# A change to a kernel

A Trainium2 kernel in Tile for eight cores. Each change is traced through the code before it is run; then its result is given, and at the end why.

## The inputs

From the reference program:

~~~python
kernel_name = 'mk_adaln_d1_jaxref_r8_506a92'
~~~

The reference program's inputs, by name, type and shape, before any split over the cores:

~~~text
L0_attn_x: bfloat16 [4, 512, 128]
L0_attn_wq: bfloat16 [128, 1024]
L0_attn_wk: bfloat16 [128, 256]
L0_attn_wv: bfloat16 [128, 256]
L0_attn_wr: bfloat16 [128, 64]
L0_attn_wo: bfloat16 [1024, 128]
L0_ffn_w_router: bfloat16 [128, 8]
L0_ffn_w_up: bfloat16 [7, 128, 512]
L0_ffn_w_gate: bfloat16 [7, 128, 512]
L0_ffn_w_down: bfloat16 [7, 512, 128]
L0_ffn_ws_up: bfloat16 [128, 512]
L0_ffn_ws_gate: bfloat16 [128, 512]
L0_ffn_ws_down: bfloat16 [512, 128]
L0_c: bfloat16 [4, 128]
L0_wmod: bfloat16 [128, 768]
~~~

## The kernel

This version passes the check below. Parts that the changes do not touch are left out, as marked.

~~~python
import math
from contextlib import ExitStack
import numpy as np
import concourse.bass as bass
from concourse import mybir
from concourse.kernels import custom_comms
DT = mybir.dt
F32, F16, BF16, F32R = DT.float32, DT.float16, DT.bfloat16, DT.float32r
ACT = mybir.ActivationFunctionType
ALU = mybir.AluOpType
AX = mybir.AxisListType
MAGIC = 12582912.0
TWO_PI = 6.283185
BIGM = 16384.0
def input_shard_spec():
    return {
        "L0_attn_x": (("core_a", "core_b"), None, None),
        "L0_attn_wq": (None, "hbm"),
        "L0_attn_wk": (None, "hbm"),
        "L0_attn_wv": (None, "hbm"),
        "L0_attn_wr": (None, "hbm"),
        "L0_attn_wo": ("hbm", None),
        "L0_c": (("core_a", "core_b"), None),
    }
def kernel(tc, ins, outs):
# ... lines 26 to 37 left out
    c32[:, 133] = MAGIC
    c16 = np.zeros((128, 384), np.float16)
    c16[:, 0:128] = np.eye(128)
    c16[:, 128:256] = np.triu(np.ones((128, 128)), 1)
    c16[:, 256:384] = 1.0
    csel = np.zeros((16, 8, 128), np.float32)
    for hl in range(2):
        for t in range(4):
            for s in range(2):
                csel[8 * hl + 4 * s + t, 4 * hl + t, 64 * s : 64 * s + 64] = 1.0
    csel_d = nc.inline_tensor(csel.reshape(16, 1024), name="cseltab")
    c32_d = nc.inline_tensor(c32, name="c32tab")
    c16_d = nc.inline_tensor(c16, name="c16tab")
    with ExitStack() as es:
        cst = es.enter_context(tc.sbuf_pool(name="cst", bufs=1))
        dram = es.enter_context(tc.tile_pool(name="dram", bufs=1, space=bass.MemoryType.DRAM))
        psW = es.enter_context(tc.psum_pool(name="psW", bufs=1))
        at = es.enter_context(ExitStack())
        psS = at.enter_context(tc.psum_pool(name="psS", bufs=3))
        psR = at.enter_context(tc.psum_pool(name="psR", bufs=2))
        psO = at.enter_context(tc.psum_pool(name="psO", bufs=2))
        pid = nc.sync.partition_id()
        g = pid % 2
        vid = nc.vector.partition_id()
        gv = vid % 2
        def ps(pool, tag, shape=(128, 512), dt=F32):
            return pool.tile(list(shape), dt, name=tag, tag=tag)
        xb = cst.tile([128, 4, 128], BF16, name="xb")
        nc.sync.dma_start(out=xb[:], in_=x_in[0].rearrange("(t p) e -> p t e", p=128))
        cc = cst.tile([128, 1], BF16, name="cc")
        nc.scalar.dma_start(out=cc[:], in_=ins["L0_c"][:, :].rearrange("o e -> e o"))
        wmod = cst.tile([128, 768], BF16, name="wmod")
        nc.scalar.dma_start(out=wmod[:], in_=ins["L0_wmod"][:, :])
        k32 = cst.tile([128, 136], F32, name="k32")
        nc.sync.dma_start(out=k32[:], in_=c32_d[:, 0:136])
        wrs = cst.tile([128, 32], BF16, name="wrs")
        nc.sync.dma_start(out=wrs[:], in_=ins["L0_attn_wr"][:, :])
        k16 = cst.tile([128, 384], F16, name="k16")
        nc.sync.dma_start(out=k16[:], in_=c16_d[:, :])
        wqs = cst.tile([128, 512], BF16, name="wqs")
        nc.sync.dma_start(out=wqs[:], in_=ins["L0_attn_wq"][:, :])
        wks = cst.tile([128, 128], BF16, name="wks")
        nc.sync.dma_start(out=wks[:], in_=ins["L0_attn_wk"][:, :])
        wvs = cst.tile([128, 128], BF16, name="wvs")
        nc.sync.dma_start(out=wvs[:], in_=ins["L0_attn_wv"][:, :])
        wos = cst.tile([128, 8, 128], BF16, name="wos")
# ... lines 84 to 86 left out
        xh = cst.tile([128, 2, 128], BF16, name="xh")
        nc.sync.dma_start(
            out=xh[:],
            in_=x_in[0, bass.ds(g * 256, 256), :].rearrange("(t p) e -> p t e", p=128),
        )
        wu = cst.tile([128, 8, 512], BF16, name="wu")
        wg = cst.tile([128, 8, 512], BF16, name="wg")
        wd = cst.tile([128, 8, 4, 128], BF16, name="wd")
        wrt = cst.tile([128, 8], BF16, name="wrt")
        id32 = k32[:, 0:128]
# ... lines 97 to 105 left out
        modc = cst.tile([128, 6], F32, name="modc")
        opc = cst.tile([128, 6], F32, name="opc")
        gab = cst.tile([128, 2, 128], F32, name="gab")
        mrow = cst.tile([128, 2, 128], F32, name="mrow")
        recv = cst.tile([128, 8, 256], F32, name="recv")
        def layernorm(wk1, src, nt, tag):
            st = wk1.tile([128, nt, 6], F32, name=tag + "st")
            mv = wk1.tile([128, nt, 2], F32, name=tag + "mv")
            sd = wk1.tile([128, nt], F32, name=tag + "sd")
            rs = wk1.tile([128, nt], F32, name=tag + "rs")
            nm = wk1.tile([128, nt], F32, name=tag + "nm")
            xn = wk1.tile([128, nt, 128], F32, name=tag + "xn")
# ... lines 118 to 132 left out
        def transpose_mod(wk1, pt, xn, nt, ica, isa, tag, wkh=None):
# ... lines 134 to 136 left out
            h32 = wk1.tile([128, n], F32, name=tag + "h32")
            hh = (wkh or wk1).tile([128, n], F16, name=tag + "hh")
            hl = (wkh or wk1).tile([128, n], F16, name=tag + "hl")
# ... lines 140 to 148 left out
        if True:
# ... lines 150 to 155 left out
            for i in range(2):
                qkt_ = wkA.tile([128, 2, 4, 512], F32R, name=f"qkt{i}")
                nc.gpsimd.memset(qkt_[64:128].bitcast(F32), 0.0)
                qktt.append(qkt_)
            ec = wk1.tile([128, 1], F32, name="ec")
# ... lines 161 to 163 left out
            rc = wk1.tile([128, 1], F32, name="rc")
            nc.vector.reciprocal(out=rc[:], in_=ec[:])
            sc = wk1.tile([128, 1], F32, name="sc")
            nc.vector.tensor_tensor(out=sc[:], in0=rc[:], in1=cc[:], op=ALU.mult)
            sc2 = wkA.tile([128, 2], F16, name="sc2")
            nc.vector.tensor_copy(out=sc2[:, 0:1], in_=sc[:])
            nc.vector.tensor_tensor(out=sc2[:, 1:2], in0=sc[:], in1=sc2[:, 0:1], op=ALU.subtract)
            pm = ps(psR, "pr")
            for j in range(6):
                nc.tensor.matmul(
                    out=pm[:, 2 * j : 2 * j + 2], lhsT=wmod[:, j * 128 : (j + 1) * 128], rhs=sc2[:],
                    start=True, stop=True,
                )
            mod2 = wk1.tile([128, 6, 2], F32, name="mod2")
# ... lines 178 to 180 left out
            _, hh, hl = transpose_mod(wk1, ps(psO, "po"), xn, 4, 1, 0, "a", wkA)
            pl = ps(psR, "pr")
# ... lines 183 to 188 left out
            lg = wk1.tile([128, 4, 8, 4], F32, name="lg")
            nc.vector.tensor_copy(out=lg[:].rearrange("p t h n -> p (t h n)"), in_=pl[:, 0:128])
            m1 = wk1.tile([128, 4, 8], F32, name="m1")
            m2 = wk1.tile([128, 4, 8], F32, name="m2")
            qmt = wk1.tile([128, 4, 8, 2, 5], F16, name="qmt")
# ... lines 194 to 199 left out
            lg2 = wk1.tile([128, 4, 8, 4], F32, name="lg2")
# ... lines 201 to 208 left out
            mem = wk1.tile([128, 4, 8, 4], F16, name="mem")
            nc.vector.tensor_tensor(out=mem[:], in0=qmt[:, :, :, 0, 0:4], in1=qmt[:, :, :, 1, 0:4], op=ALU.add)
            pc = ps(psR, "pr")
# ... lines 212 to 217 left out
            ppt = wk1.tile([128, 4, 8, 2], F16, name="ppt")
            sm = wk1.tile([128, 32, 2, 4], F32, name="sm")
# ... lines 220 to 228 left out
            wkd = wk1.tile([128, 2, 2, 4, 32], BF16, name="wkd")
# ... lines 230 to 233 left out
            wqd = wkA.tile([128, 4, 2, 2, 2, 32], BF16, name="wqd")
            def dup_wq(p):
                for lh in range(2):
                    nc.gpsimd.tensor_copy(
                        out=wqd[:, p, lh],
                        in_=wqs[:].rearrange("p (h l f) -> p h l f", l=2, f=32)[:, 2 * p : 2 * p + 2, lh, :]
                        .unsqueeze(2).to_broadcast([128, 2, 2, 32]),
                    )
            dup_wq(0)
            ppb = wk1.tile([128, 4, 4, 4, 32], F16, name="ppb")
            def spread_pos(p, eng):
                src = ppt[:].rearrange("p t h s -> p t (h s)")[:, :, 4 * p : 4 * p + 4]
                eng(out=ppb[:, p], in_=src.unsqueeze(3).to_broadcast([128, 4, 4, 32]))
            spread_pos(0, nc.vector.tensor_copy)
            for p in range(1, 4):
                spread_pos(p, nc.gpsimd.tensor_copy)
            for p in range(1, 4):
                dup_wq(p)
            pmk = ps(psR, "pr")
            for t in range(4):
                nc.tensor.matmul(
                    out=pmk[0:80, t * 128 : (t + 1) * 128],
                    lhsT=qmt[:, t].rearrange("p h s c -> p (h s c)"), rhs=id16, start=True, stop=True,
                )
            qkm = wk1.tile([80, 2, 512], F32, name="qkm")
# ... lines 259 to 262 left out
            mk_d = dram.tile([80, 2, 512], F32, name="mk_d")
            nc.sync.dma_start(out=mk_d[:], in_=qkm[:])
            kk = wkA.tile([128, 2, 2, 512], F32, name="kk")
            def project_k(kv):
                for lh in range(2):
                    pk = ps(psO, "po")
                    for i, hx in enumerate((hh, hl)):
                        nc.tensor.matmul(
                            out=pk[:], lhsT=wkd[:, kv, lh].rearrange("p r f -> p (r f)"), rhs=hx[:],
                            start=(i == 0), stop=(i == 1),
                        )
                    nc.scalar.copy(out=kk[:, kv, lh, :], in_=pk[:])
            project_k(0)
            cs = wkA.tile([128, 4, 2, 512], F32, name="cs")
            def angles(p):
                pa = ps(psS, "sc")
                for t in range(4):
                    nc.tensor.matmul(
                        out=pa[:, t * 128 : (t + 1) * 128],
                        lhsT=ppb[:, p, t].rearrange("p a f -> p (a f)"), rhs=id16, start=True, stop=True,
                    )
                a1 = wk1.tile([128, 512], F32, name="a1", bufs=2)
                if p == 0:
                    nc.vector.tensor_scalar(
                        out=a1[:], in0=pa[:], scalar1=theta, scalar2=MAGIC, op0=ALU.mult, op1=ALU.add
                    )
                    nc.vector.tensor_scalar(out=a1[:], in0=a1[:], scalar1=MAGIC, scalar2=None, op0=ALU.subtract)
                else:
                    nc.scalar.activation(out=a1[:], in_=pa[:], func=ACT.Identity, scale=theta, bias=magc)
                    nc.gpsimd.tensor_scalar(out=a1[:], in0=a1[:], scalar1=MAGIC, scalar2=None, op0=ALU.subtract)
                w, aw = cs[:, p, 1, :], cs[:, p, 0, :]
                nc.vector.scalar_tensor_tensor(
                    out=w, in0=pa[:], scalar=theta, in1=a1[:], op0=ALU.mult, op1=ALU.subtract
                )
                nc.scalar.activation(out=aw, in_=w, func=ACT.Abs)
                nc.scalar.activation(out=w, in_=w, func=ACT.Sin, scale=TWO_PI)
                nc.scalar.activation(out=aw, in_=aw, func=ACT.Sin, scale=-TWO_PI, bias=halfpi)
            angles(0)
            def rope_proj(p):
                pq = [ps(psR, "pr") for _ in range(2)]
                for lh in range(2):
                    for i, hx in enumerate((hh, hl)):
                        nc.tensor.matmul(
                            out=pq[lh][:], lhsT=wqd[:, p, lh].rearrange("p a b f -> p (a b f)"), rhs=hx[:],
                            start=(i == 0), stop=(i == 1),
                        )
                return pq
            def rope(p, pq):
                kv = p // 2
                C, S = cs[:, p, 0, :], cs[:, p, 1, :]
                stg = rq.tile([128, 2, 2, 512], F32R, name="stg", bufs=1)
                klo, khi = kk[:, kv, 0, :], kk[:, kv, 1, :]
                tk = [rq.tile([128, 512], F32, name=f"tk{i}", bufs=1) for i in range(2)]
                tq = [rq.tile([128, 512], F32, name=f"tq{i}", bufs=1) for i in range(2)]
                nc.gpsimd.tensor_tensor(out=tk[0][:], in0=khi, in1=C, op=ALU.mult)
                nc.gpsimd.tensor_tensor(out=tk[1][:], in0=klo, in1=S, op=ALU.mult)
                nc.gpsimd.tensor_tensor(out=stg[:, 1, 1, :], in0=tk[0][:], in1=tk[1][:], op=ALU.add)
                for dst, a_, b_, c_, d_, op_ in (
                    (stg[:, 0, 0, :], pq[0][:], C, pq[1][:], S, ALU.subtract),
                    (stg[:, 0, 1, :], pq[1][:], C, pq[0][:], S, ALU.add),
                    (stg[:, 1, 0, :], klo, C, khi, S, ALU.subtract),
                ):
                    nc.vector.tensor_tensor(out=tq[0][:], in0=a_, in1=b_, op=ALU.mult)
                    nc.vector.tensor_tensor(out=tq[1][:], in0=c_, in1=d_, op=ALU.mult)
                    nc.vector.tensor_tensor(out=dst, in0=tq[0][:], in1=tq[1][:], op=op_)
                qkt = qktt[p % 2]
                for r in range(4):
                    for lh in range(2):
                        nc.sync.dma_start(
                            out=qkt[32 * lh : 32 * lh + 32, :, r, :].bitcast(F32),
                            in_=stg[32 * r : 32 * r + 32, :, lh, :].bitcast(F32),
                        )
                    if r == 0:
                        nc.sync.dma_start(
                            out=qkt[64:69].bitcast(F32),
                            in_=mk_d[20 * p : 20 * p + 20].rearrange("(r c) a n -> c a r n", c=5),
                        )
            rope(0, rope_proj(0))
# ... lines 341 to 343 left out
            vv = [wkA.tile([128, 4, 2, 128], F32R, name=f"vv{s}") for s in range(2)]
            vone = wk1.tile([128, 8, 64], F32, name="vone")
            nc.gpsimd.memset(vone[:], 0.0)
            nc.gpsimd.memset(vone[:, :, 0:1], 1.0)
            for s in range(2):
                nc.gpsimd.tensor_copy(
                    out=vv[s][:].rearrange("p t k c -> p (t k) c")[:, :, 64 - 64 * s : 128 - 64 * s], in_=vone[:]
                )
            pv = ps(psR, "pr")
            for t in range(4):
                for i, hx in enumerate((hh, hl)):
                    nc.tensor.matmul(
                        out=pv[:, t * 128 : (t + 1) * 128], lhsT=hx[:, t * 128 : (t + 1) * 128], rhs=wvs[:],
                        start=(i == 0), stop=(i == 1),
                    )
# ... lines 359 to 363 left out
            wdif = wkA.tile([128, 4, 8], F32, name="wdif")
            nc.vector.tensor_tensor(out=wdif[:], in0=m2[:], in1=m1[:], op=ALU.subtract)
            late = wkA.tile([128, 1], F32, name="late")
            nc.vector.tensor_scalar(out=late[:], in0=cs[:, 3, 0, 0:1], scalar1=0.0, scalar2=None, op0=ALU.mult)
            pre.close()
            rp = at.enter_context(tc.sbuf_pool(name="rp", bufs=2))
            wor = wkA.tile([128, 8, 128], F32R, name="wor")
            ww = wkA.tile([128, 8, 2, 4], F32, name="ww")
            wsum = wkA.tile([128, 4, 8], F32, name="wsum")
            selr = wkA.tile([16, 8, 128], F32R, name="selr")
            nc.sync.dma_start(out=selr[:].rearrange("p a b -> p (a b)").bitcast(F32), in_=csel_d[:, :])
            QB = [0, 512, 1024, 1536, 2048]
            CHUNKS = (((0, 0),), ((0, 1), (0, 3)), ((1, 0),), ((1, 1), (1, 3)), ((0, 2), (1, 2)))
            base = {}
            for ci, ch in enumerate(CHUNKS):
                o = QB[ci]
                for t_, jb in ch:
                    base[t_, jb] = o
                    o += 512 - 128 * jb
            PVORDER = [(0, 0), (0, 1), (0, 3), (1, 0), (1, 1), (1, 3), (0, 2), (1, 2)]
            pw = ps(psW, "pw")
            Ps, Ys = {}, {}
            BATCH = ((0, 2), (2, 4), (4, 6), (6, 7), (7, 8))
            bof = {h: bi for bi, (h0, h1) in enumerate(BATCH) for h in range(h0, h1)}
            den = [rp.tile([8 * (h1 - h0), 128], F32, name=f"den{bi}", bufs=1) for bi, (h0, h1) in enumerate(BATCH)]
            wrow = [wkA.tile([8 * (h1 - h0), 128], F32, name=f"wr{bi}") for bi, (h0, h1) in enumerate(BATCH)]
            coef = [
                rp.tile([8 * (h1 - h0), 128], F32R, name=f"coef{bi}", bufs=1) for bi, (h0, h1) in enumerate(BATCH)
            ]
            def view(P, o0, step, cnt):
                v = P[:].rearrange("p (a b) -> p a b", b=128)
                i0, k = o0 // 128, step // 128
                return v[:, i0 : i0 + k * (cnt - 1) + 1 : k, :]
            def mask_diag(P, o0, step, cnt):
                blk = view(P, o0, step, cnt)
                nc.gpsimd.affine_select(
                    out=blk, in_=blk, compare_op=ALU.is_ge, fill=0.0, base=0,
                    pattern=[[0, cnt], [1, 128]], channel_multiplier=-1,
                )
            def qk(u, ci):
                p, r = divmod(u, 4)
                s = r % 2
                if ci == 0:
                    Ps[u] = rp.tile([128, 2560], F32R, name="P", bufs=3)
                P = Ps[u]
                qt = qktt[p % 2]
                sp = ps(psS, "sc")
                o = 0
                for t_, jb in CHUNKS[ci]:
                    n = 512 - 128 * jb
                    nc.tensor.matmul(
                        out=sp[:, o : o + n], lhsT=qt[:, 1, r - s + t_, jb * 128 : jb * 128 + 128],
                        rhs=qt[:, 0, r, jb * 128 : 512], start=True, stop=True,
                    )
                    o += n
                nc.scalar.activation(out=P[:, QB[ci] : QB[ci] + 512], in_=sp[:], func=ACT.Exp, scale=0.125)
                if ci == 3:
                    mask_diag(P, 0, 512, 4)
                    mask_diag(P, 896, 1024, 2)
                elif ci == 4:
                    mask_diag(P, 2048, 256, 2)
            pos_ = {}
            def pvm(u, lo, hi):
                p, r = divmod(u, 4)
                s, kv = r % 2, p // 2
                if lo == 0:
                    pos_[u] = ps(psO, "po")
                po, P = pos_[u], Ps[u]
                for i in range(lo, hi):
                    v, jb = PVORDER[i]
                    n = 512 - 128 * jb
                    c0 = base[v, jb]
                    nc.tensor.matmul(
                        out=po[:, jb * 128 : 512], lhsT=vv[s][:, jb, kv, :], rhs=P[:, c0 : c0 + n],
                        start=(i == 0), stop=(i == 7),
                    )
            def evac(u):
                p, r = divmod(u, 4)
                h, s = 2 * p + r // 2, r % 2
                po = pos_.pop(u)
                Ps.pop(u)
                Y = rp.tile([128, 512], F32, name=f"Y{s}", bufs=4)
                Ys[h, s] = Y
                bi = bof[h]
                row = 8 * (h - BATCH[bi][0]) + 4 * s
                if s == 0:
                    nc.scalar.copy(out=Y[0:65], in_=po[0:65])
                else:
                    nc.vector.tensor_copy(out=Y[:], in_=po[:])
                nc.gpsimd.dma_start(
                    out=den[bi][row : row + 4, :],
                    in_=Y[64 - 64 * s : 65 - 64 * s, :].rearrange("o (t c) -> o t c", t=4),
                )
            def batch_coef(bi):
                nc.vector.reciprocal(out=den[bi][:], in_=den[bi][:])
                nc.vector.tensor_tensor(out=coef[bi][:], in0=den[bi][:], in1=wrow[bi][:], op=ALU.mult)
            def post(h):
                bi = bof[h]
                nr = 8 * (BATCH[bi][1] - BATCH[bi][0])
                cb = ps(psR, "pr")
                for t in range(4):
                    nc.tensor.matmul(
                        out=cb[:, t * 128 : (t + 1) * 128], lhsT=selr[0:nr, 4 * (h - BATCH[bi][0]) + t, :],
                        rhs=coef[bi][:], start=True, stop=True,
                    )
                yT = rp.tile([128, 512], F32R, name="yT")
                for s in range(2):
                    sl = slice(64 * s, 64 * s + 64)
                    nc.vector.tensor_tensor(out=yT[sl], in0=Ys[h, s][sl], in1=cb[sl], op=ALU.mult)
                return yT
            def wo_mm(h, yT):
                for t in range(4):
                    nc.tensor.matmul(
                        out=pw[:, t * 128 : (t + 1) * 128], lhsT=yT[:, t * 128 : (t + 1) * 128],
                        rhs=wor[:, h, :], start=(h == 0 and t == 0), stop=(h == 7), skip_group_check=True,
                    )
            nc.gpsimd.tensor_copy(out=wor[:], in_=wos[:])
            nc.scalar.activation(out=wdif[:], in_=wdif[:], func=ACT.Exp, bias=late[:])
            nc.vector.tensor_scalar(out=wsum[:], in0=wdif[:], scalar1=1.0, scalar2=None, op0=ALU.add)
            nc.vector.reciprocal(out=ww[:, :, 0, :], in_=wsum[:].rearrange("p t h -> p h t"))
            nc.vector.tensor_tensor(
                out=ww[:, :, 1, :], in0=wdif[:].rearrange("p t h -> p h t"), in1=ww[:, :, 0, :], op=ALU.mult
            )
            pend = []
            with tc.manual_schedule(
                engines={mybir.EngineType.PE, mybir.EngineType.Activation, mybir.EngineType.SP}
            ):
                for u in range(17):
                    if u % 4 == 0 and u < 12:
                        rope(u // 4 + 1, rope_proj(u // 4 + 1))
                    if u == 1:
                        pwr = ps(psR, "pr")
                        for bi, (h0, h1) in enumerate(BATCH):
                            nc.tensor.matmul(
                                out=pwr[0 : 8 * (h1 - h0), 0:128],
                                lhsT=ww[:, h0:h1].rearrange("p h s t -> p (h s t)"), rhs=id32,
                                start=True, stop=True,
                            )
                            nc.vector.tensor_copy(out=wrow[bi][:], in_=pwr[0 : 8 * (h1 - h0), 0:128])
                            if bi < 4:
                                pwr = ps(psR, "pr")
                    for ci in range(5):
                        if u < 16:
                            qk(u, ci)
                        if u > 0 and ci > 0:
                            pvm(u - 1, 2 * (ci - 1), 2 * ci)
                    if u > 0:
                        evac(u - 1)
                    for bi, (h0, h1) in enumerate(BATCH):
                        if u == 2 * h1 + 2 and u < 16:
                            batch_coef(bi)
                        for h in range(h0, h1):
                            if u == 2 * h1 + 2 + (h - h0) and u < 16:
                                pend.append((h, post(h)))
                    if len(pend) > 1 or (pend and u == 15):
                        h, y = pend.pop(0)
                        wo_mm(h, y)
                    if u == 16:
                        for bi in (2, 3, 4):
                            h0, h1 = BATCH[bi]
                            if 2 * h1 + 2 >= 16:
                                batch_coef(bi)
                            for h in range(h0, h1):
                                if 2 * h1 + 2 + (h - h0) >= 16:
                                    pend.append((h, post(h)))
                                if len(pend) > 1:
                                    wo_mm(*pend.pop(0))
                        while pend:
                            wo_mm(*pend.pop(0))
                    if u == 3:
                        nc.sync.dma_start(out=wrt[:], in_=ins["L0_ffn_w_router"][:, :])
                        nc.sync.dma_start(out=wg[:, 7, :], in_=ins["L0_ffn_ws_gate"][:, :])
                        nc.sync.dma_start(out=wu[:, 7, :], in_=ins["L0_ffn_ws_up"][:, :])
                    if u in (5, 6, 7):
                        e0, e1 = ((0, 2), (2, 5), (5, 7))[u - 5]
                        nc.sync.dma_start(
                            out=wg[:, e0:e1, :], in_=ins["L0_ffn_w_gate"][e0:e1].rearrange("e d h -> d e h")
                        )
                        nc.sync.dma_start(
                            out=wu[:, e0:e1, :], in_=ins["L0_ffn_w_up"][e0:e1].rearrange("e d h -> d e h")
                        )
                    if u in (9, 10, 11, 12):
                        for e in range(2 * (u - 9), 2 * (u - 9) + 2):
                            src = ins["L0_ffn_w_down"][e] if e < 7 else ins["L0_ffn_ws_down"][:, :]
                            nc.sync.dma_start(out=wd[:, e], in_=src.rearrange("(c p) e -> p c e", p=128))
                    if u == 8:
                        pg = ps(psR, "pr")
                        scb = rp.tile([128, 2, 128], F16, name="scb", bufs=1)
                        for i in range(2):
                            nc.vector.tensor_scalar(
                                out=scb[:, i, :], in0=one16, scalar1=sc2[:, i : i + 1], scalar2=None, op0=ALU.mult
                            )
                        for j, col in enumerate((2, 5, 4, 3)):
# ... lines 557 to 561 left out
                        gsg = rp.tile([128, 256], F32, name="gsg", bufs=1)
                        gmx = rp.tile([128, 256], F32, name="gmx", bufs=1)
# ... lines 564 to 574 left out
                        nc.vector.tensor_scalar(
                            out=mrow[:, 0, :], in0=pg[:, 256:384], scalar1=1.0, scalar2=None, op0=ALU.add
                        )
                        nc.vector.tensor_copy(out=mrow[:, 1, :], in_=pg[:, 384:512])
                    if u == 10:
                        part = rq.tile([128, 8, 256], F32, name="part", tag="stg")
                        nc.gpsimd.memset(part[:], 0.0)
            nc.vector.tensor_copy(
                out=part[:, bass.ds((vid // 2) * 2 + (1 - gv), 1), :].rearrange("p o c -> p (o c)"),
                in_=pw[:, bass.ds((1 - gv) * 256, 256)],
            )
            with tc.collective(replica_groups=[list(range(8))], shared_outs=[recv[:]], sems=1) as cx:
                (rsem,) = cx.sems
                inc = cx.remote_dma_broadcast_einops(recv[:], part[:], remote_sem=rsem, rearrange="R p S f -> S p R f")
                cx.wait_inc(rsem, inc, acquire=[recv[:]])
        x1 = cst.tile([128, 2, 128], F32, name="x1")
        nc.vector.tensor_tensor(
            out=x1[:].rearrange("p t e -> p (t e)"), in0=pw[:, bass.ds(gv * 256, 256)],
            in1=recv[:, bass.ds((vid // 2) * 2 + (1 - gv), 1), :].rearrange("p o c -> p (o c)"), op=ALU.add,
        )
        at.close()
        wk1 = es.enter_context(tc.sbuf_pool(name="wk2", bufs=1))
        psF = es.enter_context(tc.psum_pool(name="psF", bufs=7))
        nc.vector.tensor_tensor(
            out=x1[:], in0=x1[:], in1=gab[:, 0:1, :].to_broadcast([128, 2, 128]), op=ALU.mult
# ... lines 600 to 603 left out
        h2b = wk1.tile([128, 256], BF16, name="h2b")
        nc.vector.tensor_copy(out=h2b[:], in_=h2[:])
        ht = wk1.tile([128, 2, 128], F32, name="ht")
        htb = wk1.tile([128, 2, 128], BF16, name="htb")
# ... lines 608 to 613 left out
        idb = wk1.tile([128, 128], BF16, name="idb")
        nc.gpsimd.tensor_copy(out=idb[:], in_=id16)
        pr = ps(psF, "f")
# ... lines 617 to 622 left out
        rl = wk1.tile([128, 2, 8], F32, name="rl")
        nc.vector.tensor_copy(out=rl[:].rearrange("p t e -> p (t e)"), in_=pr[:, 0:16])
        rm = wk1.tile([128, 2], F32, name="rm")
        nc.vector.tensor_reduce(out=rm[:], in_=rl[:], op=ALU.max, axis=AX.X)
        rmb = rm[:].unsqueeze(2).to_broadcast([128, 2, 8])
        sel = wk1.tile([128, 2, 8], BF16, name="sel")
        rd = wk1.tile([128, 2, 8], F32, name="rd")
        nc.vector.tensor_tensor(out=sel[:], in0=rl[:], in1=rmb, op=ALU.is_equal)
        dsel = wk1.tile([128, 2, 7, 128], BF16, name="dsel")
# ... lines 632 to 637 left out
        wgt = wk1.tile([128, 2, 8], F32, name="wgt")
        rsum = wk1.tile([128, 2], F32, name="rsum")
        def gate_up(srcs, tag):
            acts = []
            for c2 in range(2):
# ... lines 643 to 651 left out
                sg = wk1.tile([128, 512], BF16, name=f"sg{tag}{c2}")
                nc.scalar.activation(out=sg[:], in_=pgt[:], func=ACT.Silu)
                pa = wk1.tile([128, 512], BF16, name=f"pa{tag}{c2}")
# ... lines 655 to 657 left out
        with tc.manual_schedule(engines={mybir.EngineType.Activation}):
# ... lines 659 to 666 left out
            hm = wk1.tile([128, 7, 256], BF16, name="hm")
# ... lines 668 to 688 left out
        acc = wk1.tile([128, 2, 128], F32, name="acc")
        ob = wk1.tile([128, 2, 128], BF16, name="ob")
        allo = wk1.tile([128, 2, 8, 128], BF16, name="allo")
# ... lines 692 to 721 left out
~~~

## The check

Each version is built for the chip and then run in the instruction-level simulator with its race detector on. The run must end, and the outputs must be finite and agree with the reference within bounds. A version can fail by a data race, a semaphore race, a deadlock, NaN or inf, wrong values, a read of memory that it has not written, or a refusal by the build. The simulator fills memory that was never written with NaN and refuses most reads of bytes that still belong to an earlier tile. Tile gives a tile its slot at its first write; tiles of one tag take their slots in the order in which the code first writes them, while other ready work may be reordered; a deadlock over slots is found when the kernel is built. The race detector takes semaphore waits and drains, with what follows from them, as order. Queue order serves between TensorE's matmuls and transposes, except in the row-tile case below; on another engine it does not order a compute instruction's write after an earlier compute instruction's read, whatever the distance. It also counts as data races, when nothing orders them, two engines on one PSUM bank and 32-partition quadrant, reads included; two matmuls from different row tiles of one tiling mode into one bank and quadrant; and two Pool instructions in which different Q7 cores both read or both write the same 16 partitions, the cores being counted from each operand's start partition. A wait on an engine's compute instruction covers its earlier compute instructions. Most reads of SBUF or PSUM bytes last written under another tensor's name are refused, padding included.

## Change 1, to the kernel above

~~~diff
--- before.py
+++ after.py
@@ -40,21 +40,15 @@
     c16[:, 0:128] = np.eye(128)
     c16[:, 128:256] = np.triu(np.ones((128, 128)), 1)
     c16[:, 256:384] = 1.0
-    csel = np.zeros((16, 8, 128), np.float32)
-    for hl in range(2):
-        for t in range(4):
-            for s in range(2):
-                csel[8 * hl + 4 * s + t, 4 * hl + t, 64 * s : 64 * s + 64] = 1.0
-    csel_d = nc.inline_tensor(csel.reshape(16, 1024), name="cseltab")
     c32_d = nc.inline_tensor(c32, name="c32tab")
     c16_d = nc.inline_tensor(c16, name="c16tab")
     with ExitStack() as es:
         cst = es.enter_context(tc.sbuf_pool(name="cst", bufs=1))
         dram = es.enter_context(tc.tile_pool(name="dram", bufs=1, space=bass.MemoryType.DRAM))
-        psW = es.enter_context(tc.psum_pool(name="psW", bufs=1))
         at = es.enter_context(ExitStack())
+        psW = at.enter_context(tc.psum_pool(name="psW", bufs=1))
         psS = at.enter_context(tc.psum_pool(name="psS", bufs=3))
-        psR = at.enter_context(tc.psum_pool(name="psR", bufs=2))
+        psR = at.enter_context(tc.psum_pool(name="psR", bufs=1))
         psO = at.enter_context(tc.psum_pool(name="psO", bufs=2))
         pid = nc.sync.partition_id()
         g = pid % 2
@@ -93,6 +87,16 @@
         wg = cst.tile([128, 8, 512], BF16, name="wg")
         wd = cst.tile([128, 8, 4, 128], BF16, name="wd")
         wrt = cst.tile([128, 8], BF16, name="wrt")
+        nc.sync.dma_start(out=wrt[:], in_=ins["L0_ffn_w_router"][:, :])
+        nc.sync.dma_start(out=wg[:, 7, :], in_=ins["L0_ffn_ws_gate"][:, :])
+        nc.sync.dma_start(out=wu[:, 7, :], in_=ins["L0_ffn_ws_up"][:, :])
+        for e0, e1 in ((0, 4), (4, 7)):
+            nc.sync.dma_start(out=wg[:, e0:e1, :], in_=ins["L0_ffn_w_gate"][e0:e1].rearrange("e d h -> d e h"))
+            nc.sync.dma_start(out=wu[:, e0:e1, :], in_=ins["L0_ffn_w_up"][e0:e1].rearrange("e d h -> d e h"))
+        def load_wd():
+            for e in range(8):
+                src = ins["L0_ffn_w_down"][e] if e < 7 else ins["L0_ffn_ws_down"][:, :]
+                nc.sync.dma_start(out=wd[:, e], in_=src.rearrange("(c p) e -> p c e", p=128))
         id32 = k32[:, 0:128]
         theta = k32[:, 128:129]
         kma = k32[:, 129:130]
@@ -168,7 +172,7 @@
             sc2 = wkA.tile([128, 2], F16, name="sc2")
             nc.vector.tensor_copy(out=sc2[:, 0:1], in_=sc[:])
             nc.vector.tensor_tensor(out=sc2[:, 1:2], in0=sc[:], in1=sc2[:, 0:1], op=ALU.subtract)
-            pm = ps(psR, "pr")
+            pm = ps(psO, "po")
             for j in range(6):
                 nc.tensor.matmul(
                     out=pm[:, 2 * j : 2 * j + 2], lhsT=wmod[:, j * 128 : (j + 1) * 128], rhs=sc2[:],
@@ -249,7 +253,7 @@
                 spread_pos(p, nc.gpsimd.tensor_copy)
             for p in range(1, 4):
                 dup_wq(p)
-            pmk = ps(psR, "pr")
+            pmk = ps(psS, "sc")
             for t in range(4):
                 nc.tensor.matmul(
                     out=pmk[0:80, t * 128 : (t + 1) * 128],
@@ -298,46 +302,72 @@
                 nc.scalar.activation(out=w, in_=w, func=ACT.Sin, scale=TWO_PI)
                 nc.scalar.activation(out=aw, in_=aw, func=ACT.Sin, scale=-TWO_PI, bias=halfpi)
             angles(0)
-            def rope_proj(p):
-                pq = [ps(psR, "pr") for _ in range(2)]
+            def rope_tiles():
+                return rq.tile([128, 2, 2, 512], F32R, name="stg", bufs=1)
+            def rope_proj(p, dst, c0, n):
                 for lh in range(2):
                     for i, hx in enumerate((hh, hl)):
                         nc.tensor.matmul(
-                            out=pq[lh][:], lhsT=wqd[:, p, lh].rearrange("p a b f -> p (a b f)"), rhs=hx[:],
-                            start=(i == 0), stop=(i == 1),
+                            out=dst[:, lh, 0:n], lhsT=wqd[:, p, lh].rearrange("p a b f -> p (a b f)"),
+                            rhs=hx[:, c0 : c0 + n], start=(i == 0), stop=(i == 1),
                         )
-                return pq
-            def rope(p, pq):
+            def rope_q(p, stg, pq, c0, n):
+                C, S = cs[:, p, 0, c0 : c0 + n], cs[:, p, 1, c0 : c0 + n]
+                ta = rq.tile([128, 2, n], F32, name=f"ta{n}", bufs=1)
+                tb = rq.tile([128, 2, n], F32, name=f"tb{n}", bufs=1)
+                q = stg[:, 0, :, c0 : c0 + n]
+                for lh in range(2):
+                    nc.vector.tensor_tensor(out=tb[:, lh, :], in0=pq[:, 1 - lh, 0:n], in1=S, op=ALU.mult)
+                if n == 512:
+                    for lh in range(2):
+                        nc.vector.tensor_tensor(out=ta[:, lh, :], in0=pq[:, lh, 0:n], in1=C, op=ALU.mult)
+                else:
+                    nc.vector.tensor_tensor(
+                        out=ta[:], in0=pq[:, :, 0:n], in1=C.unsqueeze(1).to_broadcast([128, 2, n]), op=ALU.mult
+                    )
+                nc.vector.tensor_tensor(out=q[:, 0, :], in0=ta[:, 0, :], in1=tb[:, 0, :], op=ALU.subtract)
+                nc.vector.tensor_tensor(out=q[:, 1, :], in0=ta[:, 1, :], in1=tb[:, 1, :], op=ALU.add)
+            tk = [rq.tile([128, 512], F32, name=f"tk{i}", bufs=1) for i in range(4)]
+            def kparts(p):
                 kv = p // 2
-                C, S = cs[:, p, 0, :], cs[:, p, 1, :]
-                stg = rq.tile([128, 2, 2, 512], F32R, name="stg", bufs=1)
-                klo, khi = kk[:, kv, 0, :], kk[:, kv, 1, :]
-                tk = [rq.tile([128, 512], F32, name=f"tk{i}", bufs=1) for i in range(2)]
-                tq = [rq.tile([128, 512], F32, name=f"tq{i}", bufs=1) for i in range(2)]
-                nc.gpsimd.tensor_tensor(out=tk[0][:], in0=khi, in1=C, op=ALU.mult)
-                nc.gpsimd.tensor_tensor(out=tk[1][:], in0=klo, in1=S, op=ALU.mult)
-                nc.gpsimd.tensor_tensor(out=stg[:, 1, 1, :], in0=tk[0][:], in1=tk[1][:], op=ALU.add)
-                for dst, a_, b_, c_, d_, op_ in (
-                    (stg[:, 0, 0, :], pq[0][:], C, pq[1][:], S, ALU.subtract),
-                    (stg[:, 0, 1, :], pq[1][:], C, pq[0][:], S, ALU.add),
-                    (stg[:, 1, 0, :], klo, C, khi, S, ALU.subtract),
-                ):
-                    nc.vector.tensor_tensor(out=tq[0][:], in0=a_, in1=b_, op=ALU.mult)
-                    nc.vector.tensor_tensor(out=tq[1][:], in0=c_, in1=d_, op=ALU.mult)
-                    nc.vector.tensor_tensor(out=dst, in0=tq[0][:], in1=tq[1][:], op=op_)
+                return kk[:, kv, 0, :], kk[:, kv, 1, :], cs[:, p, 0, :], cs[:, p, 1, :]
+            def rope_k_pool(p, stg, i):
+                klo, khi, C, S = kparts(p)
+                if i == 0:
+                    nc.gpsimd.tensor_tensor(out=tk[0][:], in0=khi, in1=S, op=ALU.mult)
+                elif i == 1:
+                    nc.gpsimd.tensor_tensor(out=tk[1][:], in0=klo, in1=S, op=ALU.mult)
+                elif i == 2:
+                    nc.gpsimd.tensor_tensor(out=tk[2][:], in0=khi, in1=C, op=ALU.mult)
+                else:
+                    nc.gpsimd.tensor_tensor(out=stg[:, 1, 1, :], in0=tk[1][:], in1=tk[2][:], op=ALU.add)
+            def rope_k_dve(p, stg):
+                klo, khi, C, S = kparts(p)
+                nc.vector.tensor_tensor(out=tk[3][:], in0=klo, in1=C, op=ALU.mult)
+                nc.vector.tensor_tensor(out=stg[:, 1, 0, :], in0=tk[3][:], in1=tk[0][:], op=ALU.subtract)
+            def rope_mask(p):
+                nc.sync.dma_start(
+                    out=qktt[p % 2][64:69].bitcast(F32),
+                    in_=mk_d[20 * p : 20 * p + 20].rearrange("(r c) a n -> c a r n", c=5),
+                )
+            def rope_dma(p, stg, rs):
                 qkt = qktt[p % 2]
-                for r in range(4):
+                for r in rs:
                     for lh in range(2):
                         nc.sync.dma_start(
                             out=qkt[32 * lh : 32 * lh + 32, :, r, :].bitcast(F32),
                             in_=stg[32 * r : 32 * r + 32, :, lh, :].bitcast(F32),
                         )
-                    if r == 0:
-                        nc.sync.dma_start(
-                            out=qkt[64:69].bitcast(F32),
-                            in_=mk_d[20 * p : 20 * p + 20].rearrange("(r c) a n -> c a r n", c=5),
-                        )
-            rope(0, rope_proj(0))
+            pq0 = psW.tile([128, 2, 512], F32, name="pw", tag="pw")
+            rope_proj(0, pq0, 0, 512)
+            stg0 = rope_tiles()
+            rope_mask(0)
+            for i in range(4):
+                rope_k_pool(0, stg0, i)
+            rope_q(0, stg0, pq0, 0, 512)
+            rope_k_dve(0, stg0)
+            rope_dma(0, stg0, range(4))
+            load_wd()
             project_k(1)
             for p in range(1, 4):
                 angles(p)
@@ -349,7 +379,7 @@
                 nc.gpsimd.tensor_copy(
                     out=vv[s][:].rearrange("p t k c -> p (t k) c")[:, :, 64 - 64 * s : 128 - 64 * s], in_=vone[:]
                 )
-            pv = ps(psR, "pr")
+            pv = ps(psO, "po")
             for t in range(4):
                 for i, hx in enumerate((hh, hl)):
                     nc.tensor.matmul(
@@ -367,11 +397,9 @@
             nc.vector.tensor_scalar(out=late[:], in0=cs[:, 3, 0, 0:1], scalar1=0.0, scalar2=None, op0=ALU.mult)
             pre.close()
             rp = at.enter_context(tc.sbuf_pool(name="rp", bufs=2))
-            wor = wkA.tile([128, 8, 128], F32R, name="wor")
+            wor = [wkA.tile([128, 8, 130], F32R, name=f"wor{s}") for s in range(2)]
             ww = wkA.tile([128, 8, 2, 4], F32, name="ww")
             wsum = wkA.tile([128, 4, 8], F32, name="wsum")
-            selr = wkA.tile([16, 8, 128], F32R, name="selr")
-            nc.sync.dma_start(out=selr[:].rearrange("p a b -> p (a b)").bitcast(F32), in_=csel_d[:, :])
             QB = [0, 512, 1024, 1536, 2048]
             CHUNKS = (((0, 0),), ((0, 1), (0, 3)), ((1, 0),), ((1, 1), (1, 3)), ((0, 2), (1, 2)))
             base = {}
@@ -381,15 +409,8 @@
                     base[t_, jb] = o
                     o += 512 - 128 * jb
             PVORDER = [(0, 0), (0, 1), (0, 3), (1, 0), (1, 1), (1, 3), (0, 2), (1, 2)]
-            pw = ps(psW, "pw")
             Ps, Ys = {}, {}
-            BATCH = ((0, 2), (2, 4), (4, 6), (6, 7), (7, 8))
-            bof = {h: bi for bi, (h0, h1) in enumerate(BATCH) for h in range(h0, h1)}
-            den = [rp.tile([8 * (h1 - h0), 128], F32, name=f"den{bi}", bufs=1) for bi, (h0, h1) in enumerate(BATCH)]
-            wrow = [wkA.tile([8 * (h1 - h0), 128], F32, name=f"wr{bi}") for bi, (h0, h1) in enumerate(BATCH)]
-            coef = [
-                rp.tile([8 * (h1 - h0), 128], F32R, name=f"coef{bi}", bufs=1) for bi, (h0, h1) in enumerate(BATCH)
-            ]
+            acc = wkA.tile([128, 4, 128], F32, name="acc")
             def view(P, o0, step, cnt):
                 v = P[:].rearrange("p (a b) -> p a b", b=128)
                 i0, k = o0 // 128, step // 128
@@ -442,111 +463,95 @@
                 h, s = 2 * p + r // 2, r % 2
                 po = pos_.pop(u)
                 Ps.pop(u)
-                Y = rp.tile([128, 512], F32, name=f"Y{s}", bufs=4)
-                Ys[h, s] = Y
-                bi = bof[h]
-                row = 8 * (h - BATCH[bi][0]) + 4 * s
+                Y = rp.tile([128, 512], F32R, name=f"Y{s}", bufs=2)
+                Ys[u] = Y
                 if s == 0:
                     nc.scalar.copy(out=Y[0:65], in_=po[0:65])
                 else:
                     nc.vector.tensor_copy(out=Y[:], in_=po[:])
-                nc.gpsimd.dma_start(
-                    out=den[bi][row : row + 4, :],
-                    in_=Y[64 - 64 * s : 65 - 64 * s, :].rearrange("o (t c) -> o t c", t=4),
-                )
-            def batch_coef(bi):
-                nc.vector.reciprocal(out=den[bi][:], in_=den[bi][:])
-                nc.vector.tensor_tensor(out=coef[bi][:], in0=den[bi][:], in1=wrow[bi][:], op=ALU.mult)
-            def post(h):
-                bi = bof[h]
-                nr = 8 * (BATCH[bi][1] - BATCH[bi][0])
-                cb = ps(psR, "pr")
+            pw_ = {}
+            def wo_mm(u, ts):
+                p, r = divmod(u, 4)
+                h, s = 2 * p + r // 2, r % 2
+                if u not in pw_:
+                    pw_[u] = psW.tile([128, 2, 512], F32, name="pw", tag="pw")
+                kd = 65 if s == 0 else 128
+                for t in ts:
+                    nc.tensor.matmul(
+                        out=pw_[u][:, t // 2, (t % 2) * 130 : (t % 2) * 130 + 130],
+                        lhsT=Ys[u][0:kd, t * 128 : (t + 1) * 128], rhs=wor[s][0:kd, h, :], start=True, stop=True,
+                    )
+            def combine(u):
+                p, r = divmod(u, 4)
+                h, s = 2 * p + r // 2, r % 2
+                pw = pw_.pop(u)
+                Ys.pop(u)
+                cf = rp.tile([128, 2, 2], F32, name="cf", bufs=2)
+                den = pw[:, :, 0:260].rearrange("p a (b c) -> p a b c", c=130)[:, :, :, 128]
+                nc.vector.reciprocal(out=cf[:], in_=den)
+                nc.vector.tensor_tensor(
+                    out=cf[:], in0=cf[:], in1=ww[:, h, s, :].rearrange("p (a b) -> p a b", b=2), op=ALU.mult
+                )
                 for t in range(4):
-                    nc.tensor.matmul(
-                        out=cb[:, t * 128 : (t + 1) * 128], lhsT=selr[0:nr, 4 * (h - BATCH[bi][0]) + t, :],
-                        rhs=coef[bi][:], start=True, stop=True,
-                    )
-                yT = rp.tile([128, 512], F32R, name="yT")
-                for s in range(2):
-                    sl = slice(64 * s, 64 * s + 64)
-                    nc.vector.tensor_tensor(out=yT[sl], in0=Ys[h, s][sl], in1=cb[sl], op=ALU.mult)
-                return yT
-            def wo_mm(h, yT):
-                for t in range(4):
-                    nc.tensor.matmul(
-                        out=pw[:, t * 128 : (t + 1) * 128], lhsT=yT[:, t * 128 : (t + 1) * 128],
-                        rhs=wor[:, h, :], start=(h == 0 and t == 0), stop=(h == 7), skip_group_check=True,
-                    )
-            nc.gpsimd.tensor_copy(out=wor[:], in_=wos[:])
+                    src = pw[:, t // 2, (t % 2) * 130 : (t % 2) * 130 + 128]
+                    sc_ = cf[:, t // 2, t % 2 : t % 2 + 1]
+                    if u == 0:
+                        nc.vector.tensor_scalar(out=acc[:, t, :], in0=src, scalar1=sc_, scalar2=None, op0=ALU.mult)
+                    else:
+                        nc.vector.scalar_tensor_tensor(
+                            out=acc[:, t, :], in0=src, scalar=sc_, in1=acc[:, t, :], op0=ALU.mult, op1=ALU.add
+                        )
+            for s in range(2):
+                lo, dr = (64, 64) if s == 0 else (0, 0)
+                nc.vector.memset(wor[s][lo : lo + 64].bitcast(F32), 0.0)
+                nc.vector.memset(wor[s][:, :, 128:130].bitcast(F32), 0.0)
+                nc.vector.memset(wor[s][dr : dr + 1, :, 128:129].bitcast(F32), 1.0)
+                nc.gpsimd.tensor_copy(
+                    out=wor[s][64 * s : 64 * s + 64, :, 0:128], in_=wos[64 * s : 64 * s + 64]
+                )
             nc.scalar.activation(out=wdif[:], in_=wdif[:], func=ACT.Exp, bias=late[:])
             nc.vector.tensor_scalar(out=wsum[:], in0=wdif[:], scalar1=1.0, scalar2=None, op0=ALU.add)
             nc.vector.reciprocal(out=ww[:, :, 0, :], in_=wsum[:].rearrange("p t h -> p h t"))
             nc.vector.tensor_tensor(
                 out=ww[:, :, 1, :], in0=wdif[:].rearrange("p t h -> p h t"), in1=ww[:, :, 0, :], op=ALU.mult
             )
-            pend = []
+            stg = stg0
             with tc.manual_schedule(
-                engines={mybir.EngineType.PE, mybir.EngineType.Activation, mybir.EngineType.SP}
+                engines={
+                    mybir.EngineType.PE, mybir.EngineType.Activation, mybir.EngineType.SP,
+                    mybir.EngineType.DVE, mybir.EngineType.Pool,
+                }
             ):
-                for u in range(17):
-                    if u % 4 == 0 and u < 12:
-                        rope(u // 4 + 1, rope_proj(u // 4 + 1))
-                    if u == 1:
-                        pwr = ps(psR, "pr")
-                        for bi, (h0, h1) in enumerate(BATCH):
-                            nc.tensor.matmul(
-                                out=pwr[0 : 8 * (h1 - h0), 0:128],
-                                lhsT=ww[:, h0:h1].rearrange("p h s t -> p (h s t)"), rhs=id32,
-                                start=True, stop=True,
-                            )
-                            nc.vector.tensor_copy(out=wrow[bi][:], in_=pwr[0 : 8 * (h1 - h0), 0:128])
-                            if bi < 4:
-                                pwr = ps(psR, "pr")
+                rope_k_pool(1, None, 0)
+                for u in range(18):
+                    np_, k = u // 4 + 1, u % 4
+                    live = np_ < 4 and u < 16
+                    if live and k < 2:
+                        pq = psR.tile([128, 2, 256], F32, name="pr", tag="pr")
+                        rope_proj(np_, pq, 256 * k, 256)
+                        if k == 0:
+                            stg = rope_tiles()
+                            rope_mask(np_)
+                        rope_q(np_, stg, pq, 256 * k, 256)
+                    if live and k == 2:
+                        rope_k_dve(np_, stg)
+                        rope_dma(np_, stg, range(4))
                     for ci in range(5):
                         if u < 16:
                             qk(u, ci)
-                        if u > 0 and ci > 0:
+                        if 0 < u < 17 and ci > 0:
                             pvm(u - 1, 2 * (ci - 1), 2 * ci)
-                    if u > 0:
+                        if u > 1 and ci in (1, 3):
+                            wo_mm(u - 2, (ci - 1, ci))
+                    if u > 1:
+                        combine(u - 2)
+                    if 0 < u < 17:
                         evac(u - 1)
-                    for bi, (h0, h1) in enumerate(BATCH):
-                        if u == 2 * h1 + 2 and u < 16:
-                            batch_coef(bi)
-                        for h in range(h0, h1):
-                            if u == 2 * h1 + 2 + (h - h0) and u < 16:
-                                pend.append((h, post(h)))
-                    if len(pend) > 1 or (pend and u == 15):
-                        h, y = pend.pop(0)
-                        wo_mm(h, y)
-                    if u == 16:
-                        for bi in (2, 3, 4):
-                            h0, h1 = BATCH[bi]
-                            if 2 * h1 + 2 >= 16:
-                                batch_coef(bi)
-                            for h in range(h0, h1):
-                                if 2 * h1 + 2 + (h - h0) >= 16:
-                                    pend.append((h, post(h)))
-                                if len(pend) > 1:
-                                    wo_mm(*pend.pop(0))
-                        while pend:
-                            wo_mm(*pend.pop(0))
-                    if u == 3:
-                        nc.sync.dma_start(out=wrt[:], in_=ins["L0_ffn_w_router"][:, :])
-                        nc.sync.dma_start(out=wg[:, 7, :], in_=ins["L0_ffn_ws_gate"][:, :])
-                        nc.sync.dma_start(out=wu[:, 7, :], in_=ins["L0_ffn_ws_up"][:, :])
-                    if u in (5, 6, 7):
-                        e0, e1 = ((0, 2), (2, 5), (5, 7))[u - 5]
-                        nc.sync.dma_start(
-                            out=wg[:, e0:e1, :], in_=ins["L0_ffn_w_gate"][e0:e1].rearrange("e d h -> d e h")
-                        )
-                        nc.sync.dma_start(
-                            out=wu[:, e0:e1, :], in_=ins["L0_ffn_w_up"][e0:e1].rearrange("e d h -> d e h")
-                        )
-                    if u in (9, 10, 11, 12):
-                        for e in range(2 * (u - 9), 2 * (u - 9) + 2):
-                            src = ins["L0_ffn_w_down"][e] if e < 7 else ins["L0_ffn_ws_down"][:, :]
-                            nc.sync.dma_start(out=wd[:, e], in_=src.rearrange("(c p) e -> p c e", p=128))
-                    if u == 8:
+                    if live and k < 3:
+                        rope_k_pool(np_, stg, k + 1)
+                    if k == 3 and np_ < 3:
+                        rope_k_pool(np_ + 1, None, 0)
+                    if u == 6:
                         pg = ps(psR, "pr")
                         scb = rp.tile([128, 2, 128], F16, name="scb", bufs=1)
                         for i in range(2):
@@ -577,11 +582,11 @@
                         )
                         nc.vector.tensor_copy(out=mrow[:, 1, :], in_=pg[:, 384:512])
                     if u == 10:
-                        part = rq.tile([128, 8, 256], F32, name="part", tag="stg")
+                        part = rq.tile([128, 8, 256], F32, name="part", tag="part")
                         nc.gpsimd.memset(part[:], 0.0)
             nc.vector.tensor_copy(
                 out=part[:, bass.ds((vid // 2) * 2 + (1 - gv), 1), :].rearrange("p o c -> p (o c)"),
-                in_=pw[:, bass.ds((1 - gv) * 256, 256)],
+                in_=acc[:, bass.ds((1 - gv) * 2, 2), :].rearrange("p t e -> p (t e)"),
             )
             with tc.collective(replica_groups=[list(range(8))], shared_outs=[recv[:]], sems=1) as cx:
                 (rsem,) = cx.sems
@@ -589,7 +594,7 @@
                 cx.wait_inc(rsem, inc, acquire=[recv[:]])
         x1 = cst.tile([128, 2, 128], F32, name="x1")
         nc.vector.tensor_tensor(
-            out=x1[:].rearrange("p t e -> p (t e)"), in0=pw[:, bass.ds(gv * 256, 256)],
+            out=x1[:].rearrange("p t e -> p (t e)"), in0=acc[:, bass.ds(gv * 2, 2), :].rearrange("p t e -> p (t e)"),
             in1=recv[:, bass.ds((vid // 2) * 2 + (1 - gv), 1), :].rearrange("p o c -> p (o c)"), op=ALU.add,
         )
         at.close()
~~~

### Trace

1. Hunks in order.
 a. The `csel` table goes. `psW` moves under `at`, and `psR` drops from 2 slots to 1.
 b. The loads of `wrt`, `wg` and `wu` move to the front; `load_wd` is new.
 c. `pm` and `pv` move to `psO`, and `pmk` to `psS`.
 d. Rope is split into `rope_proj`, `rope_q`, `rope_k_pool`, `rope_k_dve`, `rope_mask` and `rope_dma`. Four `tk` tiles are shared, and `stg` keeps one slot. `pq0` is a two-bank tile in `psW`.
 e. `wor` becomes two [128, 8, 130] tiles. `selr`, `den`, `wrow` and `coef` go; `acc` comes.
 f. `evac` writes `Y` as F32R with 2 slots. `wo_mm` and `combine` replace `post` and `batch_coef`.
 g. The loop has 18 trips, with DVE and Pool also in manual order. `pg` moves to u == 6, and `part` gets its own tag.
 h. The collective's source and `x1` read `acc`.

2. PSUM space. A [128, 2, 512] F32 tile is 4096 bytes per partition, or 2 banks, for `psW`. With `psS` 3, `psR` 1 and `psO` 2, the sum is 8, exactly the Trainium skill's bank count ("PSUM — Partial Sum Buffer"). After `at.close()` all 8 are free, and `psF` wants 7.

3. SBUF growth. `rq` gains `tk` 2 x 2 KiB, `ta512`/`tb512` 8 KiB, `ta256`/`tb256` 4 KiB and `part` 8 KiB, and loses `tq` 4 KiB: net +20 KiB. `rp` loses 8 KiB of `Y`, 4 KiB of `yT` and 5 KiB of `den`/`coef`. `wkA` trades `wor` (2 x 4160 against 4096) and `acc` 2048 against `selr` 4096 and `wrow` 2560. The net is about +3 KiB. No exact total is taken; the printed large tiles come to roughly 198 KiB.

4. Output projection. Are the rows of `Y` read by `wo_mm` all written? For s = 0, `nc.scalar.copy(out=Y[0:65], ...)` and `kd` = 65 match. For s = 1 all 128 rows are copied. `vv[0]` places its ones in column 64 and `vv[1]` in column 0, so the denominators sit in rows 64 and 0. `wor[0]` has 1.0 at row 64, column 128, and `wor[1]` at row 0. The zero half plus the copy of `wos` covers columns 0:128, and the memset covers 128:130. Every operand byte has a writer, and column 128 of each output is the denominator.

5. PSUM of `wo_mm`. t = 0 and 1 lie in one bank at columns 0 and 130, and t = 2 and 3 in the next. Each uses `start=True, stop=True`. A later `first_mm` clears bits and not data, so the finished columns stay. `combine` reads columns 0:128 and 128 only, with one PSUM input per instruction, as VectorE allows.

6. Slots in the loop. Could one-slot `psW` block? `pq0` is last read by `rope_q(0, ...)`. At u = 2, `wo_mm(0, (0, 1))` takes the slot, `combine(0)` ends it in the same trip, and u = 3 takes it again. The last is u = 17 with unit 15. For `Y0`, units 0, 2, 4 are evacuated at trips 1, 3, 5; trip 5 needs unit 0's slot, whose reader ran in trip 2. Program order satisfies each release.

7. `psR`, one slot. u = 4 and 5 take `pq`, each consumed by `rope_q` in its trip. u = 6 takes `pg`, whose printed last read is the `mrow` copy in that trip. u = 8 takes `pq` again. The `pg` lines in between are left out. No cycle shows.

8. Prologue rope. `for i in range(4): rope_k_pool(0, stg0, i)` comes before `rope_k_dve(0, stg0)` and `rope_dma(0, stg0, range(4))`. The writers of `stg0` are `rope_q` for [:, 0, 0:2], `rope_k_dve` for [:, 1, 0] and Pool i = 3 for [:, 1, 1]. All four quarters are written before the DMA.

9. Rope inside the loop: are all four quarters written before the DMA there too? Trips for np_ = 1:
 - Before the loop: `rope_k_pool(1, None, 0)` writes `tk[0]`.
 - u = 0, k = 0: `stg = rope_tiles()` makes a new tile, and `rope_q` writes [:, 0, :, 0:256]. At the end, `rope_k_pool(np_, stg, k + 1)` with i = 1 writes `tk[1]`.
 - u = 1, k = 1: `rope_q` writes [:, 0, :, 256:512]. At the end, i = 2 writes `tk[2]`.
 - u = 2, k = 2: at the start, `rope_k_dve(np_, stg)` writes [:, 1, 0, :], then `rope_dma(np_, stg, range(4))` is issued. Only at the end of the trip does `if live and k < 3: rope_k_pool(np_, stg, k + 1)` give i = 3, which is `out=stg[:, 1, 1, :]`.
 The DMA for lh = 1 reads `in_=stg[32 * r : 32 * r + 32, :, lh, :]`, that is both [:, 0, 1, :] and [:, 1, 1, :]. The latter half has no writer in this tile at that point.

10. Could the later Pool write be ordered first? Dependencies follow the order in which the code writes accesses, so the Pool add becomes a write after the DMA's read and waits for it. SP and Pool are also both under `manual_schedule`. Nothing carries the add ahead of the DMA.

11. What do those bytes hold? `stg` has `bufs=1`, so the u = 0 tile takes over `stg0`'s slot. Its [:, 1, 1, :] quarter was last written for `stg0`, an earlier tile. The simulator refuses such a read. The same happens at u = 6 for np_ = 2 and u = 10 for np_ = 3.

12. Remaining places. `rope_mask(2)` at u = 4 overwrites `qktt[0]`, whose readers are units 0 to 3, earlier in order. `tk[0]` for the next pair is rewritten at k = 3, after `rope_k_dve` at k = 2. `acc` is set by `tensor_scalar` at unit 0 before any accumulation. The early weight loads write fresh `cst` tiles.

13. Weighing. The order in steps 9 to 11 is fixed by the code and met on every schedule at u = 2, long before any output exists. If the refusal were absent, the high half of K would come from the previous pair and the values would be wrong. The forecast is a refused read of an earlier tile's bytes in `stg[:, 1, 1, :]`.

Verdict before the run: it reads memory that it has not written, or goes out of bounds (chance of passing: 4 in 100).

### Result

The version read memory that it had not written, or went out of bounds.

~~~text
concourse.bass_interp.WorkerFailure: Worker process crashed during simulation: 1 (exit code 1), 2 (exit code 1), 3 (exit code 1), 4 (exit code 1), 5 (exit code 1), 6 (exit code 1), 7 (exit code 1), 8 (exit code 1)
Worker 1 raised RuntimeError: Attempt to read data for sbuf tensor stg_442 (id: 77) accessed memory that's potentially conflicting with
- stg_315 (line 306, id: 61)
(The other workers' errors are in this exception's `raised`, and on stderr.)
~~~

## Trying a fix

Steps 9 to 11 found it. `stg_442` is the loop tile made at u == 0, `stg_315` is `stg0`, and line 306 is the line in `rope_tiles` that makes it. The repair must put Pool's i = 3 add ahead of `rope_dma` at k == 2, for all three pairs.

~~~diff
--- before.py
+++ after.py
@@ -536,4 +536,5 @@
                     if live and k == 2:
                         rope_k_dve(np_, stg)
+                        rope_k_pool(np_, stg, 3)
                         rope_dma(np_, stg, range(4))
                     for ci in range(5):
@@ -548,5 +549,5 @@
                     if 0 < u < 17:
                         evac(u - 1)
-                    if live and k < 3:
+                    if live and k < 2:
                         rope_k_pool(np_, stg, k + 1)
                     if k == 3 and np_ < 3:
~~~

The add now has `tk[1]` and `tk[2]` from the ends of trips k == 0 and k == 1, and all four quarters of `stg` are written before the DMA. Each add still runs once, and no tile or slot is added. The add needs nothing from trip k == 2, so no wait cycle arises. The risk is a fault that the early crash hid: a Pool race around the `wor` copies, or something in the left-out `pg` lines. Chance of passing: 80 in 100.

The patched version passed the check.

The run confirms that the three adds are now issued ahead of their DMAs, and neither feared hidden fault appeared; the patched version was not run on a chip. The patch cures the fault and adds no wait beyond the missing one. It gives up only the add's place after that trip's `mask_diag` calls, so two rope steps stand back to back on Pool. The prologue needed no mending. The two hunks were tested together.

## Why change 1 failed

The rule is in the check's own text: most reads of bytes that still belong to an earlier tile are refused. Before the change, `rope` issued its Pool add into `stg[:, 1, 1, :]` ahead of its DMA loop for every pair.

By the code's order a chip would be harmed too: the DMA would copy the previous pair's rotated K half into `qkt`, giving wrong scores (not run).

The trace in hindsight. Steps 9 and 11 decided it and hold: the first ran the loop trips in order, and the second tied the gap to the single slot.

Recounted: `rq` grows by 4 + 8 + 4 + 8 - 4 = 20 KiB, `rp` shrinks by about 17 KiB, and `wkA` goes from 10752 to 10368 bytes, so about +3 KiB holds.

Step 3's total was left approximate, and step 7 rested partly on left-out `pg` lines. The patched version leaves these parts unchanged, so its pass settles the doubts over SBUF space and the `psR` slot for the check.

To carry over. When a change splits one producer into pieces spread over loop trips, list which trip and position writes each part of the staged tile, and check that the DMA reading the whole tile is issued after the last of them. A correctly ordered prologue does not vouch for the loop.
